# A change to a kernel

A Trainium2 kernel in raw Bass. Each change is traced through the code before it is run; then its result is given, and at the end why.

## The inputs

The reference program's inputs, by name, type and shape:

~~~text
x: float32 [2, 128, 256]
ctx_2048: float32 [2, 2048, 256]
mask_BxS2_bk0: bool [2, 2048]
L0_attn_in_proj_w: float32 [256, 1024]
L0_attn_conv_w: float32 [512, 1, 4]
L0_attn_conv_b: float32 [512]
L0_attn_x_proj_w: float32 [512, 160]
L0_attn_dt_proj_w: float32 [128, 512]
L0_attn_dt_proj_b: float32 [512]
L0_attn_out_proj_w: float32 [512, 256]
L0_attn_A_log: float32 [512, 16]
L0_attn_D_param: float32 [512]
L0_ffn_gate_w: float32 [16, 256]
L0_ffn_w13: float32 [16, 352, 256]
L0_ffn_w2: float32 [16, 256, 176]
L0_ffn_sw13: float32 [704, 256]
L0_ffn_sw2: float32 [256, 352]
~~~

## The kernel

This version passes the check below. Parts that the changes do not touch are left out, as marked.

~~~python
from contextlib import ExitStack
import concourse.bass as bass
from concourse import mybir
F32 = mybir.dt.float32
F32R = mybir.dt.float32r
BF16 = mybir.dt.bfloat16
U8 = mybir.dt.uint8
ALU = mybir.AluOpType
ACT = mybir.ActivationFunctionType
AX = mybir.AxisListType
def build(nc, x, ctx_t, ctx_n, mask, in_w, chan, rows, x_w, dt_w, out_w, gate_w, w13, w2, bc_rows, out):
    P = 128
    B, T, D = x.shape
    KEYS = ctx_n.shape[1]
    KD = D // P
    KB = KEYS // 512
    C = out_w.shape[0]
    CT = C // P
    R = dt_w.shape[0]
    N = (x_w.shape[1] - R) // 2
    TAPS = 4
    E = gate_w.shape[1]
    PAIRS = w13.shape[0]
    I = w13.shape[3] // 2
    TOPK = 6
    HC = [(0, P), (P, P), (2 * P, 2 * I - 2 * P)]
    SCALE = float(D) ** -0.5
    LN_EPS, RMS_EPS = 1e-5, 1e-6
    MASKED = -1e30
    QUARTERS = 4
    with ExitStack() as ctx:
        def sb(name, shape, dt=F32):
            return ctx.enter_context(nc.sbuf_tensor(name, shape, dt))
        def psum(name, shape, dt=F32):
# ... lines 35 to 39 left out
        acc_ps = psum("acc_ps", [P, 512])
        xt_ps, tok_ps = work[:, 4], work[:, 5]
        in_ps = work[:, 0:2].rearrange("p a k -> p (a k)")
# ... lines 43 to 46 left out
        def sc_ps(b, j):
            return acc_ps[:, :] if b and j == KB - 1 else work[:, (3, 2, 4)[j] if b else j, :]
# ... lines 49 to 55 left out
        def yT_ps(b, lo, hi):
            if not b and lo:
                return xt_ps[:, P:2 * P]
            return work[:, 1 if b else 3, lo * P:hi * P]
        def op_ps(b):
            return work[:, 2, 0:D] if b else tok_ps[:, D:2 * D]
        def xT_ps(l, b):
            return work[:, 1, 0:D] if l == 2 and b else xt_ps[:, 0:D]
        def lg_ps(b):
            return work[:, 2, D:D + E] if b else xt_ps[:, D:D + E]
        def gu_ps(k):
            return work[:, (3, 5, 4)[k % 3]]
        xp_ps = xt_ps[:, D:D + R + 2 * N]
        h_ps = acc_ps
        gate_ps = tr_ps
        dtT_ps = tr_ps[:, 0:T]
        bcT_ps = acc_ps[0:2 * N, 0:T]
        w13_len = PAIRS * KD * 4 * I
        w2_len = PAIRS * 3 * D
# ... lines 75 to 81 stand in the diff
            n = KD * 4 * I
            return big[:, p * n:(p + 1) * n].rearrange("p (c e i) -> p c e i", c=KD, e=2)
        def w2_off(p):
            return w13_len + (PAIRS - 1 - p) * 3 * D
        def w2_sb(p):
            return big[:, w2_off(p):w2_off(p) + 3 * D].rearrange("p (c d) -> p c d", c=3)
        inw_sb = sb("inw_sb", [P, KD, 2 * C])
        xw_sb = sb("xw_sb", [P, CT, R + 2 * N])
        dtw_sb = sb("dtw_sb", [P, C])
        outw_sb = sb("outw_sb", [P, CT, D])
        gw_sb = sb("gw_sb", [P, KD, E])
        NCH = TAPS + 2 + N
# ... lines 94 to 99 left out
        negA_sb = sb("negA_sb", [P, CT, N])
        ones_bf = sb("ones_bf", [1, P], BF16)
        ident = sb("ident", [P, P])
        diag_D = sb("diag_D", [P, CT, P])
        neghalf = sb("neghalf", [P, 3])
        x_sb = sb("x_sb", [P, B, D])
        x1_sb = sb("x1_sb", [P, B, D])
        x2_sb = x_sb
        fin_sb = x1_sb
        stats = sb("stats", [P, B, 3, 6])
        mv = sb("mv", [P, B, 3, 2])
        ve = sb("ve", [P, B, 3])
        rstd = sb("rstd", [P, B, 3])
        half_rate = sb("half_rate", [P, B])
        rate_sq = sb("rate_sq", [P, B])
        xn_sb = sb("xn_sb", [P, B, D])
        xT_sb = sb("xT_sb", [P, B, KD, T])
        probs = sb("probs", [P, 2, KEYS])
        p_sb = probs[:, 0, :]
        pT_sb = probs[:, 1, :].rearrange("p (c t) -> p c t", t=T)
        bc0 = sb("bc0", [P, 2 * N * T])
        bc_sb = [bc0[:, :], probs[:, :, :].rearrange("p a k -> p (a k)")]
        mx4 = sb("mx4", [P, B, KB])
        mx = sb("mx", [P, B])
        mxa = sb("mxa", [P, 1])
        nma = sb("nma", [P, 1])
        fa = sb("fa", [P, 1])
        sab = sb("sab", [P, 2])
        rva = sb("rva", [P, 1])
        nm = sb("nm", [P, B])
        valid = sb("valid", [P, B])
        sum4 = sb("sum4", [P, B, KB])
        rsum = sb("rsum", [P, B])
        rinv = sb("rinv", [P, B])
        rvalid = sb("rvalid", [P, B])
# ... lines 135 to 149 left out
        bcT = sb("bcT", [2 * N, B, T])
        NH = N // 2
        with ExitStack() as scan_room:
            dA = scan_room.enter_context(nc.sbuf_tensor("dA", [P, 4, NH, T], F32))
            st = scan_room.enter_context(nc.sbuf_tensor("st", [P, 4, NH, T], F32))
# ... lines 155 to 160 left out
        mask_u8 = st[0:1, 0:2].rearrange("p k n t -> p (k n t)")[:, 0:B * KEYS // 4].bitcast(U8)
# ... lines 162 to 167 left out
        mask_sb = st[0:1, 2:4].rearrange("p k n t -> p (k n t)").bitcast(BF16)
        taps = ffn_buf[:, 0:CT * TAPS * P].rearrange("p (c k q) -> p c k q", c=CT, k=TAPS)
        tile_rows = ident[0:CT, 0:CT].unsqueeze(2).to_broadcast([CT, CT, T])
        half_rows = half_ident[:, :].unsqueeze(2).to_broadcast([CT, CT, T])
# ... lines 172 to 185 left out
        ld_ctxT = [[sem(f"ld_ctxT{b}{j}") for j in range(KB)] for b in range(B)]
        ld_ctxN = [[sem(f"ld_ctxN{b}{j}") for j in range(2)] for b in range(B)]
        ld_ffn = [sem(f"ld_ffn{p}") for p in range(PAIRS)]
        ld_x = [sem(f"ld_x{b}") for b in range(B)]
        ld_bc = [[sem(f"ld_bc{b}{q}") for q in range(QUARTERS)] for b in range(B)]
        bc_saved, stored = sem("bc_saved"), sem("stored")
        s = {}
        for name in """zeroed ident_ready mask_ready ones_ready consts_ready
                half_ready A_exp A_ready pads_ready dA0_ready
                diag_ready
                scores_ready max4_done max_done nm_ready valid_ready probs_ready pT_psum pT_act pT_dve
                readout_ready sum_done rinv_done rvalid_ready x1_ready
                h_ready gate_ready hpad_ready taps_ready half_ident_ready conv_ready tanh_h u_ready tanh_g sg_ready
                xp_ready ss_ready sse_ready rr_ready dtn_ready bcn_ready
                dtT_psum dtT_ready bcT_psum bcT_ready z_psum abs_ready e_ready w_ready nc_ready
                ln_ready q_ready dt_ready dtu_ready y_psum
                dA_ready dBu_ready scan_done mulC_done yg_ready yT_psum yT_ready
                op_ready x2_ready
# ... lines 204 to 210 stand in the diff
        Y_PARTS = [(0, 0, CT - 1), (0, CT - 1, CT), (1, 0, CT - 1), (1, CT - 1, CT)]
        def pT_copied(eng, b, j):
            eng.wait_ge(s["pT_dve" if j < KB // 2 else "pT_act"], KB // 2 * b + j % (KB // 2) + 1)
        QUARTER = N // 2 * T
        DT_PARTS = (slice(0, 1), slice(1, CT))
        def w13_flat(p):
            return big[:, p * n13:(p + 1) * n13]
        def gate_up_used(eng, k):
# ... lines 219 to 221 left out
            else:
                eng.wait_ge(s["hf_ready"], k - 2 * PAIRS + 1)
        def gate_used(eng, k):
            if k < 2 * PAIRS:
                eng.wait_ge(s["prod_ready"], k // 2 + 1)
            else:
                eng.wait_ge(s["hf_ready"], k - 2 * PAIRS + 1)
        def share(b, k):
            return cw[:, b, k - 2:k - 1] if k >= 2 else rate_sq[:, b:b + 1]
        block = ctx.enter_context(nc.Block())
# ... lines 232 to 241 stand in the diff
                    sp.dma_start(ctxN_sb(b)[:, j * half:(j + 1) * half, :],
                                 nat[:, j * half:(j + 1) * half, :]).then_inc(ld_ctxN[b][j], 16)
            sp.dma_start(x_sb[:, 0, :], x[0]).then_inc(ld_x[0], 16)
            sp.dma_start(mask_u8[:, :], mask).then_inc(ld_mask, 16)
            load_ctx(0)
            sp.dma_start(x_sb[:, 1, :], x[1]).then_inc(ld_x[1], 16)
            sp.dma_start(inw_sb[:, :, :], in_w.rearrange("(c p) n -> p c n", p=P)).then_inc(ld_inw, 16)
            sp.dma_start(chan_sb[:, :, :], chan).then_inc(ld_chan, 16)
            sp.dma_start(rows_sb[:, :, :], rows.rearrange("a c p -> c a p")).then_inc(ld_rows, 16)
            sp.dma_start(xw_sb[:, :, :], x_w.rearrange("(c p) n -> p c n", p=P)).then_inc(ld_xw, 16)
            sp.dma_start(dtw_sb[:, :], dt_w).then_inc(ld_dtw, 16)
            load_ctx(1)
            sp.dma_start(outw_sb[:, :, :], out_w.rearrange("(c p) n -> p c n", p=P)).then_inc(ld_outw, 16)
            sp.dma_start(gw_sb[:, :, :], gate_w.rearrange("(c p) n -> p c n", p=P)).then_inc(ld_gw, 16)
            def load_w13(p):
                sp.dma_start(w13_sb(p), w13[p].rearrange("(c k) e i -> k c e i", k=P)).then_inc(ld_ffn[p], 16)
            def load_w2(p):
                rows = w2[p * 2 * I:(p + 1) * 2 * I, :]
                sp.dma_start(w2_sb(p)[:, 0:2, :],
                             rows[0:2 * P, :].rearrange("(c k) d -> k c d", k=P)).then_inc(ld_ffn[p], 16)
                sp.dma_start(w2_sb(p)[0:HC[2][1], 2, :], rows[2 * P:2 * I, :]).then_inc(ld_ffn[p], 16)
            def spread_bc(b):
# ... lines 264 to 270 stand in the diff
            sp.wait_ge(s["readout_ready"], 1)
            n13 = KD * 4 * I
            early = [p for p in range(PAIRS) if (p + 1) * n13 <= 2 * ctx_len]
            early2 = [p for p in range(PAIRS) if w2_off(p) >= 4 * ctx_len]
# ... lines 275 to 278 left out
            sp.wait_ge(s["readout_ready"], 2)
# ... lines 280 to 285 left out
            for b in range(B):
                sp.wait_ge(s["fin_ready"], b + 1)
                sp.dma_start(out[b], fin_sb[:, b, :]).then_inc(stored, 16)
            sp.wait_ge(stored, 16 * B)
        @block.gpsimd
        def _(pool):
            g = nc.gpsimd
            def identity():
                g.memset(ident[:, :], 0.0).then_inc(s["zeroed"], 1)
                pool.wait_ge(s["zeroed"], 1)
                g.affine_select(out=ident[:, :], in_=ident[:, :], compare_op=ALU.not_equal, fill=1.0, base=0,
                                pattern=[[-1, P]], channel_multiplier=1).then_inc(s["ident_ready"], 1)
                g.memset(neghalf[:, :], -0.5).then_inc(s["consts_ready"], 1)
# ... lines 299 to 305 stand in the diff
                if l == 2:
                    pool.wait_ge(rstd_ready, B * l + b + 1)
                    g.tensor_scalar(half_rate[:, b:b + 1], rstd[:, b, 2:3], 0.5, None, ALU.mult)\
                        .then_inc(s["half_rate_ready"], 1)
                    pool.wait_ge(s["half_rate_ready"], b + 1)
                    g.tensor_tensor(rate_sq[:, b:b + 1], half_rate[:, b:b + 1], rstd[:, b, 2:3],
                                    ALU.mult).then_inc(s["rate_sq_ready"], 1)
            def rsqrt_rms(b):
                pool.wait_ge(s["ss_ready"], 3 * (b + 1))
                g.tensor_scalar(sse[:, b, :], ss[:, b, :], RMS_EPS, None, ALU.add).then_inc(s["sse_ready"], 1)
                pool.wait_ge(s["sse_ready"], b + 1)
                g.tensor_tensor(rr[:, b, :], sse[:, b, :], neghalf[:, :], ALU.pow).then_inc(s["rr_ready"], 1)
            def make_taps(k):
                pool.wait_ge(s["half_ready"], 1)
                lo, hi = CT // 2 * k, CT // 2 * (k + 1)
                n = TAPS * (hi - lo)
                g.tensor_tensor(taps[:, lo:hi].rearrange("p c k q -> p (c k) q"),
                                ident[:, :].unsqueeze(1).to_broadcast([P, n, P]),
                                half_sb[:, lo:hi, :].rearrange("p c k -> p (c k)").unsqueeze(2).to_broadcast([P, n, P]),
                                ALU.mult).then_inc(s["taps_ready"], 1)
            def times_c(m):
                b, half = m // (2 * CT), m % 2
                lo = (N + half * NH) * T
                flat = st[:, m % 4].rearrange("p n t -> p (n t)")
# ... lines 330 to 394 left out
        def _(act):
            a = nc.scalar
            def xT_copy(l, b):
                act.wait_ge(xT_psum, B * l + b + 1)
                a.copy(xT_sb[:, b].rearrange("p c t -> p (c t)"), xT_ps(l, b)).then_inc(xT_ready, 1)
            def softmax_exp(b, lo, hi):
                first = not b and lo < KB // 2
                if first:
                    act.wait_ge(s["nma_ready"], 1)
                else:
# ... lines 405 to 415 stand in the diff
            def gate_tanh(b):
                if b:
                    act.wait_ge(s["dt_ready"], 2 * b)
                act.wait_ge(s["gate_ready"], b + 1)
                a.activation(thg[:, :, :].rearrange("p c t -> p (c t)"), gate_ps[:, :], ACT.Tanh,
                             scale=0.5).then_inc(s["tanh_g"], 1)
            def hpad_copy(b):
                if b:
                    act.wait_ge(s["conv_ready"], b)
                    act.wait_ge(s["tap_done"], TAPS * (CT - CONV_PE[0]))
# ... lines 426 to 430 left out
            def conv_tanh(b, part):
                n = CONV_PE[b]
                if part:
                    act.wait_ge(s["tap_done"], TAPS * (CT - n))
# ... lines 435 to 441 left out
            def squares(b):
                act.wait_ge(s["xp_ready"], b + 1)
                for k, (lo, n) in enumerate([(0, R), (R, N), (R + N, N)]):
                    a.activation(z_sb[:, k, 0:n], xp_ps[:, lo:lo + n], ACT.Square, scale=float(n) ** -0.5,
                                 accum_out=ss[:, b, k:k + 1]).then_inc(s["ss_ready"], 1)
# ... lines 447 to 460 left out
            def decays(b, i, half):
# ... lines 462 to 469 left out
                for n in range(NH):
                    nn = half * NH + n
                    last = a.activation(dA[:, m % 4, n, 1:T], dt_sb[:, b, i, 1:T], ACT.Exp,
                                        scale=negA_sb[:, i, nn:nn + 1])
                last.then_inc(s["dA_ready"], 1)
            def gate_exp(b):
                act.wait_ge(s["nlr_ready"], b + 1)
                a.activation(ex[:, :], lg_ps(b), ACT.Exp, bias=nlg[:, b:b + 1], scale=rstd[:, b, 2:3],
                             accum_out=exs[:, :]).then_inc(s["ex_ready"], 1)
            def ffn_tanh(b, p, *es):
                for e in es or range(2):
# ... lines 481 to 488 left out
                    if not b:
# ... lines 490 to 493 left out
                        a.activation(up_w[:, k % 4, :], gu_ps(k)[:, I:2 * I], ACT.Identity,
                                     scale=share(0, k)).then_inc(s["up_ready"], 1)
# ... lines 496 to 507 left out
            def yT_copy(q):
                b, lo, hi = Y_PARTS[q]
# ... lines 510 to 636 left out
        def _(dve):
            v = nc.vector
            def ln_stats(l, b, src):
                if l == 0:
                    dve.wait_ge(ld_x[b], 16)
                v.bn_stats(stats[:, b, l, :], src).then_inc(bn_done, 1)
                dve.wait_ge(bn_done, B * l + b + 1)
                v.bn_aggr(mv[:, b, l, :], stats[:, b, l, :]).then_inc(var_ready, 1)
            def ln_apply(l, b, src):
                if l:
                    dve.wait_ge(xT_psum, B * (l - 1) + b + 1)
# ... lines 648 to 653 stand in the diff
                dve.wait_ge(xT_psum, B + b + 1)
                dve.wait_ge(var_ready, 2 * B + b + 1)
                v.tensor_scalar(xn_sb[:, b, :], x2_sb[:, b, :], mv[:, b, 2, 0:1], None, ALU.subtract).then_inc(xn_ready, 1)
            def bank_max(b, j):
                dve.wait_ge(s["scores_ready"], KB * b + j + 1)
                v.reduce_max(mx4[:, b, j:j + 1], sc_ps(b, j), AX.X).then_inc(s["max4_done"], 1)
            def group_max():
# ... lines 661 to 672 stand in the diff
                dve.wait_ge(s["pT_psum"], KB * b + j + 1)
                v.tensor_copy(probs[:, 1, j * 512:(j + 1) * 512], sc_ps(b, j)).then_inc(s["pT_dve"], 1)
            def attn_sums(b):
                dve.wait_ge(s["probs_ready"], KB * (b + 1))
                if b:
                    v.reduce_sum(rsum[:, b:b + 1], sum4[:, b, :], AX.X).then_inc(s["sum_done"], 1)
                else:
                    v.reduce_sum(sab[:, :], sum4[:, b, :].rearrange("p (g j) -> p g j", g=2), AX.X).then_inc(s["sum2_done"], 1)
                    dve.wait_ge(s["sum2_done"], 1)
                    dve.wait_ge(s["fa_ready"], 1)
                    v.scalar_tensor_tensor(out=rsum[:, 0:1], in0=sab[:, 0:1], scalar=fa[:, 0:1], in1=sab[:, 1:2],
                                           op0=ALU.mult, op1=ALU.add).then_inc(s["sum_done"], 1)
                dve.wait_ge(s["sum_done"], b + 1)
                v.reciprocal(rinv[:, b:b + 1], rsum[:, b:b + 1]).then_inc(s["rinv_done"], 1)
                dve.wait_ge(s["rinv_done"], b + 1)
                dve.wait_ge(s["valid_ready"], b + 1)
                v.tensor_tensor(rvalid[:, b:b + 1], rinv[:, b:b + 1], valid[:, b:b + 1],
                                ALU.mult).then_inc(s["rvalid_ready"], 1)
            def half_residual():
                dve.wait_ge(s["rvalid_ready"], 1)
                v.tensor_tensor(rva[:, :], rvalid[:, 0:1], fa[:, :], ALU.mult).then_inc(s["rva_ready"], 1)
                dve.wait_ge(s["rva_ready"], 1)
                dve.wait_ge(s["readout_a"], 1)
                v.scalar_tensor_tensor(out=x1_sb[:, 0, :], in0=tr_ps[:, 0:D], scalar=rva[:, 0:1],
                                       in1=x_sb[:, 0, :], op0=ALU.mult, op1=ALU.add).then_inc(s["x1_half"], 1)
            def residual1(b):
                if not b:
                    dve.wait_ge(s["x1_half"], 1)
                dve.wait_ge(s["readout_ready"], b + 1)
                dve.wait_ge(s["rvalid_ready"], b + 1)
                v.scalar_tensor_tensor(out=x1_sb[:, b, :], in0=ro_ps(b), scalar=rvalid[:, b:b + 1],
                                       in1=x_sb[:, b, :] if b else x1_sb[:, b, :], op0=ALU.mult,
                                       op1=ALU.add).then_inc(s["x1_ready"], 1)
                dve.wait_ge(s["x1_ready"], b + 1)
                ln_stats(1, b, x1_sb[:, b, :])
            def gate_sum(b):
                dve.wait_ge(s["tanh_g"], b + 1)
                v.scalar_tensor_tensor(out=sg_sb[:, b].rearrange("p c t -> p (c t)"),
                                       in0=thg[:, :, :].rearrange("p c t -> p (c t)"), scalar=1.0,
                                       in1=gate_ps[:, :], op0=ALU.add, op1=ALU.mult).then_inc(s["sg_ready"], 1)
# ... lines 713 to 751 left out
                v.tensor_copy(bcT[:, b, :], bcT_ps).then_inc(s["bcT_ready"], 1)
# ... lines 753 to 755 left out
            def softplus_rounding(b):
                dve.wait_ge(s["w_ready"], b + 1)
                v.scalar_tensor_tensor(out=thg[:, :, :], in0=cg[:, :, :], scalar=-1.0, in1=thg[:, :, :],
                                       op0=ALU.add, op1=ALU.subtract).then_inc(s["nc_ready"], 1)
            def softplus_base(b):
                dve.wait_ge(s["nc_ready"], b + 1)
                v.scalar_tensor_tensor(out=z_sb[:, :, :], in0=z_tiles(b), scalar=0.0, in1=thg[:, :, :],
                                       op0=ALU.max, op1=ALU.subtract).then_inc(s["q_ready"], 1)
            def softplus_dt(b, k):
# ... lines 765 to 767 left out
                v.tensor_tensor(dt_sb[:, b, part], z_sb[:, part, :], th[:, part, :], ALU.add)\
                    .then_inc(s["dt_ready"], 1)
            def softplus_dtu(b, k):
                dve.wait_ge(s["dt_ready"], 2 * b + k + 1)
                part = DT_PARTS[k]
                v.tensor_tensor(dtu_sb[:, b, part], dt_sb[:, b, part], u_sb[:, b, part], ALU.mult)\
                    .then_inc(s["dtu_ready"], 1)
            def inputs(m):
# ... lines 776 to 786 stand in the diff
            def recur(m):
                dve.wait_ge(s["dA_ready"], m + 1)
                dve.wait_ge(s["dBu_ready"], m + 1)
                if m == 2:
                    dve.wait_ge(s["scores_ready"], 2 * KB)
                if m >= 4:
                    dve.wait_ge(s["y_psum"], m - 3)
                v.tensor_tensor_scan(st[:, m % 4].rearrange("p n t -> p (n t)"),
                                     dA[:, m % 4].rearrange("p n t -> p (n t)"), in_ps, 0.0,
                                     ALU.mult, ALU.add).then_inc(s["scan_done"], 1)
            def times_c_last(b):
                m = 2 * CT * (b + 1) - 1
# ... lines 799 to 805 stand in the diff
                dve.wait_ge(s["sg_ready"], b + 1)
                sg = sg_sb[:, b].rearrange("p c t -> p (c t)")[:, lo * P:hi * P]
                v.scalar_tensor_tensor(out=sg, in0=y_ps(b, lo, hi), scalar=0.5, in1=sg,
                                       op0=ALU.mult, op1=ALU.mult).then_inc(s["yg_ready"], 1)
            def residual2(b):
                dve.wait_ge(s["op_ready"], b + 1)
                v.tensor_tensor(x2_sb[:, b, :], op_ps(b), x1_sb[:, b, :], ALU.add).then_inc(s["x2_ready"], 1)
                dve.wait_ge(s["x2_ready"], b + 1)
                ln_stats(2, b, x2_sb[:, b, :])
            def route(b):
# ... lines 816 to 818 left out
                v.tensor_reduce(nlg[:, b:b + 1], lg_ps(b), AX.X, ALU.max, negate=True).then_inc(s["nlg_ready"], 1)
                dve.wait_ge(s["nlg_ready"], b + 1)
                dve.wait_ge(rstd_ready, 2 * B + b + 1)
                v.tensor_scalar(nlg[:, b:b + 1], nlg[:, b:b + 1], rstd[:, b, 2:3], None, ALU.mult).then_inc(s["nlr_ready"], 1)
# ... lines 823 to 860 left out
            def x_low():
                dve.wait_ge(s["x_hi_ready"], 1)
                v.tensor_tensor(x_lo[:, :], xT_sb[:, 1].rearrange("p c t -> p (c t)"), x_hi[:, :].bitcast(F32),
                                ALU.subtract).then_inc(s["x_lo_ready"], 1)
            def ffn_h(p):
                if p == 0:
                    dve.wait_ge(s["rate_sq_ready"], B)
                elif p == 1:
# ... lines 869 to 871 left out
                if p >= 2:
                    dve.wait_ge(s["tr_ready"], PAIRS + p - 1)
                for e in range(2):
                    k = 2 * (PAIRS + p) + e
                    dve.wait_ge(s["t1_ready"], k + 1)
                    v.scalar_tensor_tensor(out=h_sb[:, p % 2, e * I:(e + 1) * I], in0=tg[:, k % 4, :],
                                           scalar=share(1, 2 * p + e),
                                           in1=gu_ps(k)[:, I:2 * I], op0=ALU.mult, op1=ALU.mult)\
                        .then_inc(s["hf_ready"], 1)
            def finish(b):
                dve.wait_ge(s["w2_done"], PAIRS * (b + 1))
                v.tensor_tensor(fin_sb[:, b, :], acc_ps[:, b * D:(b + 1) * D], x2_sb[:, b, :],
                                ALU.add).then_inc(s["fin_ready"], 1)
            def constants():
                v.memset(ones_bf[:, :], 1.0).then_inc(s["ones_ready"], 1)
                v.memset(hpad[:, :, 0:TAPS - 1], 0.0).then_inc(s["pads_ready"], 1)
                for k in range(4):
# ... lines 889 to 897 stand in the diff
                v.tensor_scalar(half_ident[:, :], ident[0:CT, 0:CT], 0.5, None, ALU.mult)\
                    .then_inc(s["half_ident_ready"], 1)
            def negate_rates():
                dve.wait_ge(s["A_exp"], 1)
                v.tensor_scalar(negA_sb[:, :, :], negA_sb[:, :, :], -1.0, None, ALU.mult).then_inc(s["A_ready"], 1)
            def half_taps():
                dve.wait_ge(ld_chan, 16)
                v.tensor_scalar(half_sb[:, :, :], chan_sb[:, :, 0:TAPS], 0.5, None, ALU.mult)\
                    .then_inc(s["half_ready"], 1)
                v.tensor_scalar(half_b[:, :], chan_sb[:, :, TAPS], 0.5, None, ALU.mult).then_inc(s["half_ready"], 1)
            def diagonal_D():
                dve.wait_ge(ld_chan, 16)
                dve.wait_ge(s["ident_ready"], 1)
                v.tensor_tensor(diag_D[:, :, :], ident[:, :].unsqueeze(1).to_broadcast([P, CT, P]),
# ... lines 912 to 920 stand in the diff
            bank_max(0, 2)
            pT_copy(0, 0)
            pT_copy(0, 1)
            bank_max(0, 3)
            row_max(0)
# ... lines 926 to 933 stand in the diff
            norm1(0)
            half_taps()
            conv_half()
# ... lines 937 to 1056 left out
        def _(pe):
            t_ = nc.tensor
            def warm_up(n, rhs, bank):
                pe.wait_ge(s["ident_ready"], 1)
                for _ in range(n):
                    t_.matmul(bank[:, 0:rhs.shape[-1]], ident[:, :], rhs, start=True, stop=True)
            def xT(l, b):
                pe.wait_ge(xn_ready, B * l + b + 1)
                if l == 0 and b == 0:
                    pe.wait_ge(s["ident_ready"], 1)
                if l == 2 and b == 0:
                    pe.wait_ge(s["dtn_ready"], B)
                    pe.wait_ge(s["bcn_ready"], B)
                for c in range(KD):
# ... lines 1071 to 1078 stand in the diff
                elif b and j == 2:
                    pe.wait_ge(s["bcn_ready"], 1)
                elif b:
                    pe.wait_ge(s["bcT_ready"], 1)
                lo = b * KEYS + j * 512
                t_.matmul(sc_ps(b, j), ones_bf[:, :], mask_sb[:, lo:lo + 512], start=True, stop=False)
            def scores(b, j):
                if j == 0:
# ... lines 1087 to 1093 stand in the diff
                pe.wait_ge(s["probs_ready"], KB * b + j + 1)
                for c in range(4):
                    lo = j * 512 + c * P
                    last = t_.transpose(sc_ps(b, j)[:, c * P:(c + 1) * P], p_sb[:, lo:lo + P], ident[:, :])
                last.then_inc(s["pT_psum"], 1)
            def readout(b, c0, n):
                for c in range(c0, c0 + n):
                    j = c // 4
                    if c % 4 == 0:
                        pT_copied(pe, b, j)
                        pe.wait_ge(ld_ctxN[b][j // 2], 16)
                    group = 4 * KB if b else 2 * KB
                    last = t_.matmul(ro_ps(b) if b or c >= group else tr_ps[:, 0:D], pT_sb[:, c, :], ctxN_sb(b)[:, c, :],
                                     start=(c % group == 0), stop=(c % group == group - 1))
                    if not b and c == group - 1:
                        last.then_inc(s["readout_a"], 1)
                if c0 + n == 4 * KB:
                    last.then_inc(s["readout_ready"], 1)
            def in_proj(b):
# ... lines 1113 to 1118 left out
                for i in range(CT):
                    bank = h_ps if i < CONV_PE[b] else tok_ps
                    for c in range(KD):
                        last = t_.matmul(bank[:, i * T:(i + 1) * T], inw_sb[:, c, i * P:(i + 1) * P],
# ... lines 1123 to 1125 left out
            def gate_proj(b, c):
# ... lines 1127 to 1131 left out
                last = t_.matmul(gate_ps[:, :], xT_sb[:, b, c, :], inw_sb[:, c, C:2 * C],
# ... lines 1133 to 1135 left out
            def conv(b):
# ... lines 1137 to 1144 left out
                for i in range(n):
                    for k in range(TAPS):
                        last = t_.matmul(conv_ps[:, i * T:(i + 1) * T], taps[:, i, k, :], hpad[:, i, k:k + T],
                                         start=False, stop=(i == n - 1 and k == TAPS - 1))
                last.then_inc(s["conv_ready"], 1)
            def x_proj(b):
# ... lines 1151 to 1153 left out
                for i in range(CT):
                    if i == 0:
                        pe.wait_ge(s["u_ready"], 2 * b + 1)
                    elif not b and i == CONV_PE[b]:
                        pe.wait_ge(s["u_ready"], 2)
                    last = t_.matmul(xp_ps, u_sb[:, b, i, :], xw_sb[:, i, :], start=(i == 0), stop=(i == CT - 1))
                last.then_inc(s["xp_ready"], 1)
            def turn_dt(b):
                pe.wait_ge(s["dtn_ready"], b + 1)
                pe.wait_ge(s["sg_ready"], b + 1)
                t_.transpose(dtT_ps, dtn[:, :], ident[:, :]).then_inc(s["dtT_psum"], 1)
            def turn_bc(b):
# ... lines 1166 to 1171 stand in the diff
                    pe.wait_ge(s["hpad_dve"], 1)
                pe.wait_ge(ld_rows, 16)
                t_.matmul(z_ps(b).rearrange("p (c t) -> p c t", c=CT), rows_sb[:, 1, :], tile_rows, start=True, stop=False)
            def dt_proj(b):
                pe.wait_ge(s["dtT_ready"], b + 1)
                pe.wait_ge(ld_dtw, 16)
                for i in range(CT):
                    last = t_.matmul(z_ps(b)[:, i * T:(i + 1) * T], dtw_sb[:, i * P:(i + 1) * P], dtT[:, :],
                                     start=False, stop=(i == CT - 1))
                last.then_inc(s["z_psum"], 1)
# ... lines 1182 to 1188 stand in the diff
                if half == 0:
                    if m == 0:
                        pe.wait_ge(s["diag_ready"], 1)
# ... lines 1192 to 1194 left out
                        pe.wait_ge(s["dtn_ready"], B)
                        pe.wait_ge(s["bcn_ready"], B)
                    if m == 4 * CT - 2:
# ... lines 1198 to 1203 stand in the diff
            def turn_y(q):
                b, lo, hi = Y_PARTS[q]
                pe.wait_ge(s["yg_ready"], q + 1)
# ... lines 1207 to 1211 left out
                for i in range(lo, hi):
                    last = t_.transpose(yT_ps(b, lo, hi)[:, (i - lo) * P:(i - lo + 1) * P], sg_sb[:, b, i, :], ident[:, :])
                last.then_inc(s["yT_psum"], 1)
            def out_proj(q):
                b, lo, hi = Y_PARTS[q]
                pe.wait_ge(s["yT_ready"], q + 1)
                pe.wait_ge(ld_outw, 16)
                for i in range(lo, hi):
                    last = t_.matmul(op_ps(b), u_sb[:, b, i, :], outw_sb[:, i, :], start=(i == 0), stop=(i == CT - 1))
                if hi == CT:
                    last.then_inc(s["op_ready"], 1)
            def router(b):
                pe.wait_ge(xT_ready, 2 * B + b + 1)
                pe.wait_ge(ld_gw, 16)
                for c in range(KD):
                    last = t_.matmul(lg_ps(b), xT_sb[:, b, c, :], gw_sb[:, c, :], start=(c == 0), stop=(c == KD - 1))
                last.then_inc(s["lg_ready"], 1)
            def gate_up(b, p, *es):
                pe.wait_ge(ld_ffn[p], 48)
                for e in es or range(2):
# ... lines 1232 to 1236 left out
                    if b:
# ... lines 1238 to 1240 left out
                        for c in range(KD):
                            at = (2 * c + e) * 2 * I
# ... lines 1243 to 1245 left out
                            for x_part, w_part in ((xh, w_hi), (xh, w_lo), (xl, w_hi)):
                                last = t_.matmul(gu_ps(k)[:, 0:2 * I], x_part, w_part,
                                                 start=(c == 0 and w_part is w_hi and x_part is xh),
                                                 stop=(c == KD - 1 and x_part is xl))
                    else:
                        for c in range(KD):
                            last = t_.matmul(gu_ps(k)[:, 0:2 * I], xT_sb[:, b, c, :], w13_sb(p)[:, c, e, :],
                                             start=(c == 0), stop=(c == KD - 1))
                    last.then_inc(s["gu_ready"], 1)
            def turn_h(b, p):
# ... lines 1256 to 1259 left out
                src = h_sb[:, p % 2] if b else h0_sb[:, p % 3]
                if k:
                    pe.wait_ge(s["hT_ready"], 2 * k)
                for c, (lo, m) in enumerate(HC):
                    last = t_.transpose(tr_ps[0:m, c * P:c * P + T], src[:, lo:lo + m], ident[:, :])
                last.then_inc(s["tr_ready"], 1)
            def down(b, p):
                k = PAIRS * b + p
                pe.wait_ge(s["hT_ready"], 2 * k + 2)
                pe.wait_ge(ld_ffn[p], 48)
                if p == 0 and b:
                    pe.wait_ge(s["fin_ready"], b)
                elif p == 0:
                    pe.wait_ge(s["bcT_ready"], B)
                for c, (lo, m) in enumerate(HC):
                    last = t_.matmul(acc_ps[:, b * D:(b + 1) * D], hT[0:m, k % 2, c * P:(c + 1) * P],
                                     w2_sb(p)[0:m, c, :], start=(p == 0 and c == 0),
# ... lines 1277 to 1291 stand in the diff
            scores(0, 3)
            readout(0, 0, 2)
            readout(0, 2, 2)
# ... lines 1295 to 1300 left out
            xT(0, 1)
            readout(0, 12, 2)
            readout(0, 14, 2)
            mask_bias(1, 0)
            mask_bias(1, 1)
            scores(1, 0)
# ... lines 1307 to 1310 left out
            gate_proj(0, 1)
            scores(1, 1)
            turn_dt(0)
# ... lines 1314 to 1319 stand in the diff
            scores(1, 3)
            transposes(1, 0)
            transposes(1, 1)
# ... lines 1323 to 1435 left out
def kernel(**inputs):
# ... lines 1437 to 1440 left out
    C = a["L0_attn_out_proj_w"].shape[0]
    chan = np.concatenate([a["L0_attn_conv_w"][:, 0, :], a["L0_attn_conv_b"][:, None], a["L0_attn_D_param"][:, None],
                           a["L0_attn_A_log"]], axis=1)
    rows = np.stack([a["L0_attn_conv_b"], a["L0_attn_dt_proj_b"]]).reshape(2, C // 128, 128)
    chan = chan.reshape(C // 128, 128, -1).transpose(1, 0, 2)
    E, I2, D = a["L0_ffn_w13"].shape
    I = I2 // 2
# ... lines 1448 to 1455 stand in the diff
    }
    arrays = {k: np.ascontiguousarray(v) for k, v in arrays.items()}
    nc = bacc.Bacc("TRN2", target_bir_lowering=False, num_devices=1)
    args = [nc.dram_tensor(f"in_{k}", v.shape, mybir.dt.from_np(v.dtype), kind="ExternalInput").ap()
            for k, v in arrays.items()]
    out = nc.dram_tensor("out_0", a["x"].shape, F32, kind="ExternalOutput").ap()
# ... lines 1462 to 1465 left out
~~~

## The check

Each version is built for the chip and then run in the instruction-level simulator with its race detector on. The run must end, and the outputs must be finite and agree with the reference within bounds. A version can fail by a data race, a semaphore race, a deadlock, NaN or inf, wrong values, a read of memory that it has not written, or a refusal by the build. The simulator fills memory that was never written with NaN and refuses most reads of bytes that still belong to an earlier tile.

## Change 1, to the kernel above

~~~diff
--- before.py
+++ after.py
@@ -75,7 +75,7 @@
         big = sb("big", [P, w13_len + w2_len])
         ctx_len = KD * KEYS
         def ctxT_sb(b):
-            return big[:, 2 * b * ctx_len:(2 * b + 1) * ctx_len].rearrange("p (c k) -> p c k", c=KD)
+            return big[:, 2 * b * ctx_len:(2 * b + 1) * ctx_len].rearrange("p (j c k) -> p j c k", j=KB, c=KD)
         def ctxN_sb(b):
             return big[:, (2 * b + 1) * ctx_len:(2 * b + 2) * ctx_len].rearrange("p (c d) -> p c d", d=D)
         def w13_sb(p):
@@ -204,7 +204,7 @@
                 lg_ready nlg_ready ex_ready exr_ready sc_ready v8_ready v8s_ready tks_ready rep_ready chosen_ready
                 tke_ready tkr_ready cw_ready sentinel
                 gu_ready tg_ready up_ready t1_ready prod_ready hi_ready lo_dve lo_pool x_hi_ready x_lo_ready
-                hf_ready tr_ready hT_ready w2_done fin_ready hpad_dve tap_done mulC_dve maxa_done nma_ready fa_ready sum2_done rva_ready readout_a x1_half half_rate_ready rate_sq_ready nlr_ready""".split():
+                hf_ready tr_ready hT_ready w2_done fin_ready hpad_dve tap_done mulC_dve maxa_done nma_ready picked fa_ready sum2_done rva_ready readout_a x1_half half_rate_ready rate_sq_ready nlr_ready""".split():
             s[name] = sem(name)
         bn_done, var_ready, ve_ready = sem("bn_done"), sem("var_ready"), sem("ve_ready")
         rstd_ready, xn_ready, xT_psum, xT_ready = sem("rstd_ready"), sem("xn_ready"), sem("xT_psum"), sem("xT_ready")
@@ -232,10 +232,8 @@
         @block.sync
         def _(sp):
             def load_ctx(b):
-                src = ctx_t[b].rearrange("(c p) k -> p c k", p=P)
                 for j in range(KB):
-                    sp.dma_start(ctxT_sb(b)[:, :, j * 512:(j + 1) * 512],
-                                 src[:, :, j * 512:(j + 1) * 512]).then_inc(ld_ctxT[b][j], 16)
+                    sp.dma_start(ctxT_sb(b)[:, j], ctx_t[b, j]).then_inc(ld_ctxT[b][j], 16)
                 nat = ctx_n[b].rearrange("(c p) d -> p c d", p=P)
                 half = KEYS // P // 2
                 for j in range(2):
@@ -264,7 +262,7 @@
                 sp.wait_ge(s["bcT_ready"], b + 1)
                 sp.dma_start(bc_rows[b].rearrange("a h (n t) -> (a h n) t", t=T), bcT[:, b, :]).then_inc(bc_saved, 16)
                 sp.wait_ge(bc_saved, 16 * (b + 1))
-                for q in range(QUARTERS):
+                for q in range(QUARTERS) if b else (1, 2, 0, 3):
                     sp.dma_start(bc_sb[b][:, q * QUARTER:(q + 1) * QUARTER],
                                  bc_rows[b, q // 2, q % 2:q % 2 + 1, :].to_broadcast([P, QUARTER])).then_inc(ld_bc[b][q], 16)
             spread_bc(0)
@@ -299,7 +297,11 @@
                 pool.wait_ge(s["consts_ready"], 1)
             def rsqrt_var(l, b):
                 pool.wait_ge(var_ready, B * l + b + 1)
-                g.tensor_scalar(ve[:, b, l:l + 1], mv[:, b, l, 1:2], LN_EPS, None, ALU.add).then_inc(ve_ready, 1)
+                if l == 0:
+                    g.tensor_scalar(ve[:, b, l:l + 1], mv[:, b, l, 1:2], LN_EPS, float(D), ALU.add,
+                                    ALU.mult).then_inc(ve_ready, 1)
+                else:
+                    g.tensor_scalar(ve[:, b, l:l + 1], mv[:, b, l, 1:2], LN_EPS, None, ALU.add).then_inc(ve_ready, 1)
                 pool.wait_ge(ve_ready, B * l + b + 1)
                 g.tensor_tensor(rstd[:, b, l:l + 1], ve[:, b, l:l + 1], neghalf[:, 0:1],
                                 ALU.pow).then_inc(rstd_ready, 1)
@@ -405,11 +407,11 @@
                     act.wait_ge(s["nm_ready"], b + 1)
                 for j in range(lo, hi):
                     a.activation(p_sb[:, j * 512:(j + 1) * 512], sc_ps(b, j), ACT.Exp,
-                                 bias=nma[:, :] if first else nm[:, b:b + 1], scale=SCALE, accum_out=sum4[:, b, j:j + 1]).then_inc(s["probs_ready"], 1)
+                                 bias=nma[:, :] if first else nm[:, b:b + 1], scale=rstd[:, b, 0:1], accum_out=sum4[:, b, j:j + 1]).then_inc(s["probs_ready"], 1)
             def rescale():
                 act.wait_ge(s["nm_ready"], 1)
                 act.wait_ge(s["maxa_done"], 1)
-                a.activation(fa[:, :], mxa[:, :], ACT.Exp, bias=nm[:, 0:1], scale=SCALE).then_inc(s["fa_ready"], 1)
+                a.activation(fa[:, :], mxa[:, :], ACT.Exp, bias=nm[:, 0:1], scale=rstd[:, 0, 0:1]).then_inc(s["fa_ready"], 1)
             def pT_copy(b, j):
                 act.wait_ge(s["pT_psum"], KB * b + j + 1)
                 a.copy(probs[:, 1, j * 512:(j + 1) * 512], sc_ps(b, j)).then_inc(s["pT_act"], 1)
@@ -648,6 +650,9 @@
                 dve.wait_ge(rstd_ready, B * l + b + 1)
                 v.tensor_scalar(xn_sb[:, b, :], src, mv[:, b, l, 0:1], rstd[:, b, l:l + 1],
                                 ALU.subtract, ALU.mult).then_inc(xn_ready, 1)
+            def centre0(b):
+                dve.wait_ge(var_ready, b + 1)
+                v.tensor_scalar(xn_sb[:, b, :], x_sb[:, b, :], mv[:, b, 0, 0:1], None, ALU.subtract).then_inc(xn_ready, 1)
             def norm1(b):
                 ln_apply(1, b, x1_sb[:, b, :])
             def norm2(b):
@@ -661,12 +666,15 @@
                 dve.wait_ge(s["max4_done"], KB // 2)
                 v.reduce_max(mxa[:, :], mx4[:, 0, 0:KB // 2], AX.X).then_inc(s["maxa_done"], 1)
                 dve.wait_ge(s["maxa_done"], 1)
-                v.tensor_scalar(nma[:, :], mxa[:, :], -SCALE, None, ALU.mult).then_inc(s["nma_ready"], 1)
+                dve.wait_ge(rstd_ready, 1)
+                v.tensor_scalar(nma[:, :], mxa[:, :], rstd[:, 0, 0:1], -1.0, ALU.mult, ALU.mult).then_inc(s["nma_ready"], 1)
             def row_max(b):
                 dve.wait_ge(s["max4_done"], KB * (b + 1))
                 v.reduce_max(mx[:, b:b + 1], mx4[:, b, :], AX.X).then_inc(s["max_done"], 1)
                 dve.wait_ge(s["max_done"], b + 1)
-                v.tensor_scalar(nm[:, b:b + 1], mx[:, b:b + 1], -SCALE, None, ALU.mult).then_inc(s["nm_ready"], 1)
+                dve.wait_ge(rstd_ready, b + 1)
+                v.tensor_scalar(nm[:, b:b + 1], mx[:, b:b + 1], rstd[:, b, 0:1], -1.0, ALU.mult,
+                                ALU.mult).then_inc(s["nm_ready"], 1)
                 v.tensor_scalar(valid[:, b:b + 1], mx[:, b:b + 1], 0.1 * MASKED, None,
                                 ALU.is_gt).then_inc(s["valid_ready"], 1)
             def pT_copy(b, j):
@@ -776,11 +784,13 @@
                 b, i, half = m // (2 * CT), m // 2 % CT, m % 2
                 if i <= 1 and not half:
                     dve.wait_ge(s["dtu_ready"], 2 * b + i + 1)
-                if i == 0:
+                if m == 0:
+                    dve.wait_ge(s["picked"], 1)
+                elif i == 0 or m == 2:
                     dve.wait_ge(ld_bc[b][half], 16)
                 if m:
                     dve.wait_ge(s["scan_done"], m)
-                bm = bc_sb[b][:, half * NH * T:(half + 1) * NH * T].rearrange("p (n t) -> p n t", n=NH)
+                bm = in_ps.rearrange("p (n t) -> p n t", n=NH) if m == 0 else bc_sb[b][:, half * NH * T:(half + 1) * NH * T].rearrange("p (n t) -> p n t", n=NH)
                 v.tensor_tensor(in_ps.rearrange("p (n t) -> p n t", n=NH), bm,
                                 dtu_sb[:, b, i:i + 1, :].to_broadcast([P, NH, T]),
                                 ALU.mult).then_inc(s["dBu_ready"], 1)
@@ -799,7 +809,10 @@
                 flat = st[:, m % 4].rearrange("p n t -> p (n t)")
                 dve.wait_ge(s["scan_done"], m + 1)
                 dve.wait_ge(ld_bc[b][3], 16)
-                v.tensor_tensor(flat, flat, bc_sb[b][:, (N + NH) * T:2 * N * T], ALU.mult).then_inc(s["mulC_dve"], 1)
+                for q in range(2):
+                    at = slice(q * NH * T // 2, (q + 1) * NH * T // 2)
+                    v.tensor_tensor(flat[:, at], flat[:, at], bc_sb[b][:, (N + NH) * T:2 * N * T][:, at],
+                                    ALU.mult).then_inc(s["mulC_dve"], 1)
             def gated(q):
                 b, lo, hi = Y_PARTS[q]
                 dve.wait_ge(s["y_psum"], 2 * (CT * b + hi))
@@ -889,9 +902,9 @@
                     v.memset(dA[:, k, :, 0:1], 0.0).then_inc(s["dA0_ready"], 1)
                 v.memset(sc[:, E:E + 1], -1.0).then_inc(s["sentinel"], 1)
                 v.memset(sc[:, E + 1:E + 2], -2.0).then_inc(s["sentinel"], 1)
-            def mask_row(b):
+            def mask_row(b, lo, hi):
                 dve.wait_ge(ld_mask, 16)
-                v.tensor_scalar(mask_sb[:, b * KEYS:(b + 1) * KEYS], mask_u8[:, b * KEYS:(b + 1) * KEYS],
+                v.tensor_scalar(mask_sb[:, b * KEYS + lo:b * KEYS + hi], mask_u8[:, b * KEYS + lo:b * KEYS + hi],
                                 1.0, -MASKED, ALU.subtract, ALU.mult).then_inc(s["mask_ready"], 1)
             def identity_copies():
                 dve.wait_ge(s["ident_ready"], 1)
@@ -912,9 +925,10 @@
                                 chan_sb[:, :, TAPS + 1:TAPS + 2].to_broadcast([P, CT, P]),
                                 ALU.mult).then_inc(s["diag_ready"], 1)
             ln_stats(0, 0, x_sb[:, 0, :])
+            centre0(0)
             constants()
-            mask_row(0)
-            ln_apply(0, 0, x_sb[:, 0, :])
+            mask_row(0, 0, KEYS // 2)
+            mask_row(0, KEYS // 2, KEYS)
             bank_max(0, 0)
             bank_max(0, 1)
             group_max()
@@ -926,8 +940,8 @@
             ln_stats(0, 1, x_sb[:, 1, :])
             identity_copies()
             diagonal_D()
-            ln_apply(0, 1, x_sb[:, 1, :])
-            mask_row(1)
+            centre0(1)
+            mask_row(1, 0, KEYS)
             attn_sums(0)
             half_residual()
             residual1(0)
@@ -1071,8 +1085,9 @@
                     last = t_.transpose(xT_ps(l, b)[:, c * P:(c + 1) * P], xn_sb[:, b, c * P:(c + 1) * P], ident[:, :])
                 last.then_inc(xT_psum, 1)
             def mask_bias(b, j):
+                if b == 0 and j == KB // 2 or j == 0:
+                    pe.wait_ge(s["mask_ready"], 3 if b else 1 + j // (KB // 2))
                 if j == 0:
-                    pe.wait_ge(s["mask_ready"], b + 1)
                     pe.wait_ge(s["ones_ready"], 1)
                 if b and j < 2:
                     pT_copied(pe, 0, (3, 2)[j])
@@ -1087,7 +1102,7 @@
                     pe.wait_ge(xT_ready, b + 1)
                 pe.wait_ge(ld_ctxT[b][j], 16)
                 for c in range(KD):
-                    last = t_.matmul(sc_ps(b, j), xT_sb[:, b, c, :], ctxT_sb(b)[:, c, j * 512:(j + 1) * 512],
+                    last = t_.matmul(sc_ps(b, j), xT_sb[:, b, c, :], ctxT_sb(b)[:, j, c, :],
                                      start=False, stop=(c == KD - 1))
                 last.then_inc(s["scores_ready"], 1)
             def transposes(b, j):
@@ -1166,6 +1181,13 @@
                 pe.wait_ge(s["bcn_ready"], b + 1)
                 pe.wait_ge(s["hpad_ready"], b + 1)
                 t_.transpose(bcT_ps, bcn[:, :, :].rearrange("p a n -> p (a n)"), ident[:, :]).then_inc(s["bcT_psum"], 1)
+            def pick_B():
+                pe.wait_ge(s["bcT_ready"], 1)
+                pT_copied(pe, 0, KB // 2 - 1)
+                for n in range(NH):
+                    last = t_.matmul(in_ps[:, n * T:(n + 1) * T], ident[0:2 * N, n:n + 1].to_broadcast([2 * N, P]),
+                                     bcT[:, 0, :], start=True, stop=True)
+                last.then_inc(s["picked"], 1)
             def dt_bias(b):
                 pe.wait_ge(s["x1_ready"], b + 1)
                 if not b:
@@ -1182,7 +1204,7 @@
             def sum_states(m):
                 b, i, half = m // (2 * CT), m // 2 % CT, m % 2
                 if m % (2 * CT) == 2 * CT - 1:
-                    pe.wait_ge(s["mulC_dve"], b + 1)
+                    pe.wait_ge(s["mulC_dve"], 2 * b + 1)
                 else:
                     pe.wait_ge(s["mulC_done"], m + 1 - b)
                 y = y_ps(b, i, i + 1)
@@ -1198,6 +1220,8 @@
                         pe.wait_ge(s["scan_done"], 4 * CT)
                     t_.matmul(y, u_sb[:, b, i, :], diag_D[:, i, :], start=True, stop=False)
                 for n in range(NH):
+                    if n == NH // 2 and m % (2 * CT) == 2 * CT - 1:
+                        pe.wait_ge(s["mulC_dve"], 2 * b + 2)
                     last = t_.matmul(y, st[:, m % 4, n, :], ident[:, :], start=False,
                                      stop=(half == 1 and n == NH - 1), is_transpose=True)
                 last.then_inc(s["y_psum"], 1)
@@ -1277,15 +1301,13 @@
                                      stop=(p == PAIRS - 1 and c == 2))
                 last.then_inc(s["w2_done"], 1)
             warm_up(9, ident[:, :], acc_ps)
-            warm_up(2, ident[:, :], acc_ps)
+            xT(0, 0)
             mask_bias(0, 0)
             mask_bias(0, 1)
-            xT(0, 0)
+            mask_bias(0, 2)
+            scores(0, 0)
             mask_bias(0, 3)
-            scores(0, 0)
-            mask_bias(0, 2)
             scores(0, 1)
-            warm_up(8, ident[:, :], acc_ps)
             scores(0, 2)
             transposes(0, 0)
             transposes(0, 1)
@@ -1314,6 +1336,7 @@
             dt_bias(0)
             turn_bc(0)
             dt_proj(0)
+            pick_B()
             mask_bias(1, 3)
             mask_bias(1, 2)
             scores(1, 2)
@@ -1448,8 +1471,10 @@
     sw13 = a["L0_ffn_sw13"].reshape(2, 2, I, D).transpose(1, 0, 2, 3).reshape(2, I2, D)
     w13 = np.concatenate([sw13, a["L0_ffn_w13"]], axis=0).reshape(-1, 2, I2, D).transpose(0, 3, 1, 2)
     w2 = np.concatenate([a["L0_ffn_sw2"].T, a["L0_ffn_w2"].transpose(0, 2, 1).reshape(-1, D)], axis=0)
+    n_b, n_keys, n_d = a["ctx_2048"].shape
+    ctx_t = a["ctx_2048"].reshape(n_b, n_keys // 512, 512, n_d // 128, 128).transpose(0, 1, 4, 3, 2)
     arrays = {
-        "x": a["x"], "ctx_t": a["ctx_2048"].transpose(0, 2, 1), "ctx_n": a["ctx_2048"],
+        "x": a["x"], "ctx_t": ctx_t, "ctx_n": a["ctx_2048"],
         "mask": a["mask_BxS2_bk0"].reshape(1, -1), "in_w": a["L0_attn_in_proj_w"], "chan": chan, "rows": rows,
         "x_w": a["L0_attn_x_proj_w"], "dt_w": a["L0_attn_dt_proj_w"], "out_w": a["L0_attn_out_proj_w"],
         "gate_w": a["L0_ffn_gate_w"].T, "w13": w13, "w2": w2,
~~~

### Trace

1. Hunks in order.
- `ctxT_sb` becomes `[P, KB, KD, 512]` over the same bytes of `big`.
- New semaphore `picked`.
- `load_ctx` copies `ctx_t[b, j]` into `ctxT_sb(b)[:, j]`.
- `spread_bc(0)` issues its quarters in the order 1, 2, 0, 3.
- `rsqrt_var` at l=0 multiplies by D before the power.
- Both attention Exp sites take `scale=rstd[:, b, 0:1]`.
- New `centre0` writes `xn_sb`; `nma` and `nm` use `rstd`.
- `inputs(0)` reads `in_ps` in place of `bc_sb[0]`, and m=2 gains a wait.
- `times_c_last` is split in two; `mulC_dve` now rises by 2 per batch.
- `mask_row` takes a range; `mask_ready` now reaches 3.
- The DVE call order, the `mask_bias` waits and the scores addressing change.
- New `pick_B` writes PSUM banks 0 and 1.
- `sum_states` has new thresholds, the opening PE order changes with warm-ups dropped, and the host builds a new `ctx_t`.

2. Context layout. The host reshapes to (b, j, 512, c, 128) and transposes by (0,1,4,3,2), giving (b, j, p, c, k). So `ctx_t[b, j]` is `[128, KD, 512]`, the shape of `ctxT_sb(b)[:, j]`. Feature c*128+p meets `xT_sb[:, b, c, :]`, and key j*512+k meets mask column `lo = b*KEYS + j*512`. One DMA per j feeds `ld_ctxT[b][j]`, and scores waits 16 on it. KB*KD*512 equals `ctx_len`, so the overlap with the later `w13` loads is unchanged; those follow `readout_ready`. Closed.

3. Normalisation algebra. `ve = (var+eps)*D`, so rstd at l=0 equals the old rstd times D^-0.5, which is `SCALE`. `centre0` gives x-mean; scores are linear in it, so Exp with that scale gives the old exponent. Does any printed code still use l=0 rstd as the plain value? `ln_apply(0, ...)` is called no longer, and `half_rate`, `gate_exp` and `route` use index 2. The bias is `-mx*rstd`, consistent with the scale. Rescale uses `exp(mxa*rstd + nm)`, also consistent.

4. Masked keys. An unmasked key adds 0 and a masked one -1e30. With a positive rstd, masked exponents stay hugely negative and Exp gives 0. `valid` still compares raw `mx` with `0.1 * MASKED`. Suspicion: if the maximum itself is -1e30, does `fma(x, scale, bias)` cancel? The Trainium skill's ScalarE page states a single-rounding affine. `nm` is a rounded product, and a power-of-two `SCALE` was exact where rstd is not, so a residue of about 1e21 could reach Exp. It needs all of one batch's keys, or the first 1024 of batch 0, to be masked. The printed code does not give the mask data, so this remains a data-dependent risk, not a finding.

5. Ordering of rstd. `group_max` waits `rstd_ready` 1, and `row_max(b)` waits b+1. ACT reads rstd after `nma_ready` or `nm_ready`, which follow those DVE waits, so Pool's write is ordered. Column l=0 is written once per b. Can it deadlock? `rsqrt_var(0,0)` needs `var_ready` 1 from `ln_stats(0,0)`, the first DVE work. For `row_max(1)`, `ln_stats(0,1)` comes right after the first batch's maximum work. Closed.

6. `centre0`. It waits `var_ready` b+1, so `mv` on the same engine is landed. `xn_ready` rises once per b, as `ln_apply` did, and `xT(0,b)` waits b+1. `xn_sb[:, b]` has no earlier reader. `x_sb` was awaited through `ld_x` on the same queue.

7. Mask row. DVE increments `mask_ready` to 1 for batch 0 keys 0..1023, 2 for keys 1024..2047, and 3 for batch 1. PE waits 1 at (0,0), 2 at (0,2), 3 at (1,0). The new opening order is (0,0), (0,1), (0,2), scores(0,0), (0,3), so j=1 is covered by the first wait and j=3 by the second. Each j has its own bank, so its `start=True` clears no other open group. Earlier `xT(0,0)` writes bank 4 only and waits `xn_ready` and `ident_ready`. The dropped warm-ups incremented nothing.

8. `pick_B` values. With NH*T filling two 512-column banks, each matmul covers T columns inside one bank. The stationary operand is column n of the identity over 2N partitions, repeated P times, so the output on each partition is `bcT[n, 0, t]`. Quarter 0 of `bc_rows[0]` is rows (a=0, h=0, n=0..NH-1), the same rows. Each matmul has start and stop, accumulating nothing, so clearing the bank's bits harms no neighbour. Both operands start at partition 0 in SBUF; the output is fp32 PSUM. The Trainium skill does not say that a zero column step is barred for an fp32 stationary operand.

9. Who else holds banks 0 and 1? Batch 0 scores and transposes 0 and 1 did. `pT_copied(pe, 0, KB // 2 - 1)` waits `pT_dve` 2, so both DVE copies are done; ACT's Exp reads preceded the transposes through `probs_ready`. Batch 1 scores use banks 3, 2, 4 and `acc_ps`. Is `z_ps(0)` there, just written by `dt_proj(0)`? Its definition is left out. However, `dt_bias(0)` waits `x1_ready` and `hpad_dve`, which cover readers of a readout bank and of h; h lies in `acc_ps` or `tok_ps`. That points to bank 5, though it is not proof. A convolution result there would have been read before `u_ready`, hence before `bcT_ready`.

10. `pick_B` waits. `bcT_ready` 1 follows the DVE copy fed by `turn_bc(0)`, earlier on PE. The next PE call, `mask_bias(1,3)`, already had that wait, so no new cycle arises. `ident` was awaited earlier on PE.

11. `inputs(0)` waits `picked`, then multiplies `in_ps` by `dtu` into `in_ps`. One input is in PSUM, meeting the Trainium skill's PSUM page limit of one PSUM tensor input for VectorE. Input and output coincide element for element. The scan reads after `dBu_ready` 1. At m=1 the wait is `ld_bc[0][1]`; at m=2, first user of quarter 0, it is `ld_bc[0][0]`. m=4 and 6 follow on the same queue. m=8 waits `ld_bc[1][0]`. Separate semaphores make the reordered quarter loads safe.

12. `times_c_last` covers states 0..NH/2-1, then the rest. For b=0, PE waits 1 before n=0 and 2 before n=NH/2; for b=1, 3 and 4. At m=7 and m=15 half is 1, so no diagonal matmul intervenes. `scan_done` m+1 precedes both products. Any further waiter on `mulC_dve` is unprinted.

13. Ranking. No certain fault was met. The riskiest new access is the PE write of `in_ps` in `pick_B`, closed on printed lines by `pT_copied(pe, 0, KB // 2 - 1)` and, toward DVE, by `picked`. The residual risks are the unseen `z_ps`, fully masked halves, and unprinted users of the renumbered semaphores. The forecast is a pass.

Verdict before the run: it passes the check (chance of passing: 82 in 100).

### Result

The version produced NaN or inf.

~~~text
NonfiniteError: dt.float32@work_set:[[3072, 128], [1, 512]]_acted has 37376 nonfinite elements, 57.03125%
~~~

## Trying a fix

Step 4 found it: its residue makes Exp infinite. The pattern spans `work`, 3072 words a partition; 37376 is 73 whole rows of 512, likely those whose rounded `nm` or `nma` leaves a positive residue. A power-of-two `MASKED` makes every such product exact, at both Exp sites and `rescale`.

~~~diff
--- before.py
+++ after.py
@@ -27,5 +27,5 @@
     SCALE = float(D) ** -0.5
     LN_EPS, RMS_EPS = 1e-5, 1e-6
-    MASKED = -1e30
+    MASKED = -(2.0 ** 100)
     QUARTERS = 4
     with ExitStack() as ctx:
~~~

The value is exact in bfloat16 and absorbs the scores, so a fully masked maximum times `rstd` only shifts an exponent. The bias cancels it exactly, Exp gives 1, the sum stays positive and `valid` zeroes the row. Size and sign barely change, so partly masked rows behave as before. The risk is a second fault hidden by this one: the unseen `z_ps` bank under `pick_B`, or an unprinted waiter on `mulC_dve` or `mask_ready`. Chance of passing: 88 in 100.

The patched version passed the check.

The pass confirms that the rounding of the bias caused the inf, since only the constant changed; no chip ran it. It does not show which group of keys was masked. "The pattern spans `work`" is too wide: it covers 512 words in each of 128 partitions, at a step of 3072 words, so 37376 is counted out of 65536, or 73 of the 128 rows. The patch cures the fault and gives up nothing of the change. "both Exp sites and `rescale`" counts one too many: `rescale` is the second site. Subtracting the maximum before scaling by `rstd` should also serve, since that difference is exactly zero for a fully masked group; it was not run.

## Why change 1 failed

The deciding rule is the Trainium skill's ScalarE page: scale and bias form one fused multiply-add with a single rounding, so the bias's own rounding error reaches Exp uncancelled. Before the change the factor was `SCALE`, exactly 1/16 for a D of 256, which the earlier pass fits, and that error was zero. The page measured the affine on trn2, so a chip would be harmed.

The trace in hindsight. Step 4 had the mechanism and the size, then set it aside as "a data-dependent risk, not a finding". Its sentence "masked exponents stay hugely negative and Exp gives 0" is false for a fully masked group. The mask is not printed, but the kernel computes `valid` with `0.1 * MASKED` and multiplies `rinv` by it, which has a use only for rows whose keys are all masked. Such rows are supported input, and the change broke them.

Step 3 is false as arithmetic: "gives the old exponent" and "also consistent" hold in real numbers, not in fp32 at 1e30 with an rstd that is no power of two.

Step 13 listed "fully masked halves" among the residual risks, beside the unseen `z_ps` and unprinted semaphore users, though step 4 had a worked path to a wrong value; its forecast of a pass is false. The patched version passed with every ordering line of the change in place. Its constant also makes the argument of `fa` exactly zero when all of batch 0 is masked.

To carry over. When a fixed power-of-two softmax scale becomes a per-row factor, evaluate the fused `scale * x + bias` in fp32 for a fully masked group: with a huge mask constant that is no power of two, the rounded bias need no longer cancel the exact product.
